# A change to a kernel

A Trainium2 kernel in Tile for eight cores. Each change is traced through the code before it is run; then its result is given, and at the end why.

## The inputs

From the reference program:

~~~python
kernel_name = 'mk_flamingo_gated_d1_seqx_r8_923132'
~~~

The reference program's inputs, by name, type and shape, before any split over the cores:

~~~text
x: bfloat16 [32, 64, 512]
ctx_4096: bfloat16 [32, 64, 512]
mask_1x1xSxS2_ff0: bfloat16 [1, 1, 64, 64]
g_xattn: bfloat16 [1]
g_ffn: bfloat16 [1]
L0_xattn_Wq: bfloat16 [4096, 512]
L0_xattn_Wk: bfloat16 [1024, 512]
L0_xattn_Wv: bfloat16 [1024, 512]
L0_xattn_Wo: bfloat16 [512, 4096]
L0_xattn_q_norm_w: bfloat16 [128]
L0_xattn_k_norm_w: bfloat16 [128]
L0_ffn_gate_w: bfloat16 [16, 512]
L0_ffn_w_gate_up: bfloat16 [16, 256, 512]
L0_ffn_w_down: bfloat16 [16, 512, 128]
L0_ffn_shared_w_gate_up: bfloat16 [1024, 512]
L0_ffn_shared_w_down: bfloat16 [512, 512]
~~~

## The kernel

This version passes the check below.

~~~python
from concourse import mybir
from concourse.masks import make_identity
import concourse.bass as bass
from concourse.libnrt import ArmIdentity
from concourse.kernels.custom_comms.operand import get_peer_info
BF = mybir.dt.bfloat16
F32 = mybir.dt.float32
FH = mybir.dt.float16
ALU = mybir.AluOpType
ACT = mybir.ActivationFunctionType
AX = mybir.AxisListType
PSUM = bass.MemoryType.PSUM
def input_shard_spec():
    C = ("core_a", "core_b", "hbm")
    return {
        "x": (C, None, None),
        "ctx_4096": (C, None, None),
        "L0_xattn_Wq": (C, None),
        "L0_xattn_Wv": (C, None),
        "L0_xattn_Wo": (None, C),
        "L0_ffn_w_gate_up": (C, None, None),
        "L0_ffn_w_down": (C, None, None),
        "L0_ffn_shared_w_gate_up": (C, None),
        "L0_ffn_shared_w_down": (C, None),
    }
def kernel(tc, ins, outs):
    nc = tc.nc
    out = outs[0]
    x, ctx = ins["x"], ins["ctx_4096"]
    Wq, Wk, Wv, Wo = (ins["L0_xattn_" + n] for n in ("Wq", "Wk", "Wv", "Wo"))
    GU, DN = ins["L0_ffn_w_gate_up"], ins["L0_ffn_w_down"]
    SGU, SD, GW = ins["L0_ffn_shared_w_gate_up"], ins["L0_ffn_shared_w_down"], ins["L0_ffn_gate_w"]
    mask = ins["mask_1x1xSxS2_ff0"]
    groups = [list(range(8))]
    NG = 8
    with (
        tc.sbuf_pool(name="per", bufs=1) as per,
        tc.sbuf_pool(name="wk", bufs=2) as wk,
        tc.tile_pool(name="psA", bufs=2, space=PSUM) as psA,
        tc.tile_pool(name="psB", bufs=1, space=PSUM) as psB,
    ):
        early_cm = tc.sbuf_pool(name="early", bufs=1)
        early = early_cm.__enter__()
        ctx_n = early.tile([128, 2, 512], BF, name="ctx_n")
        x_n = per.tile([128, 2, 512], BF, name="x_n")
        wq_n = early.tile([128, 4, 512], BF, name="wq_n")
        wk_n = early.tile([128, 4, 512], BF, name="wk_n")
        wks_n = early.tile([64, 512], BF, name="wks_n")
        wv_n = early.tile([128, 512], BF, name="wv_n")
        wo_n = early.tile([128, 4, 512], BF, name="wo_n")
        gu_n = early.tile([128, 4, 512], BF, name="gu_n")
        dn_n = early.tile([128, 2, 4, 128], BF, name="dn_n")
        sgu_n = early.tile([128, 512], BF, name="sgu_n")
        sd_n = early.tile([64, 512], BF, name="sd_n")
        gw_n = early.tile([16, 512], BF, name="gw_n")
        maskt = per.tile([128, 64], BF, name="maskt")
        nw = per.tile([128, 2], BF, name="nw")
        gts = per.tile([128, 2], BF, name="gts")
        ctx_r = ctx[:, :, :].rearrange("(t b) s d -> (b s) t d", b=2)
        x_r = x[:, :, :].rearrange("(t b) s d -> (b s) t d", b=2)
        wk_r = Wk[:, :].rearrange("(a p) f -> p a f", p=128)
        wq_r = Wq[:, :].rearrange("(a p) f -> p a f", p=128)
        pid = nc.scalar.partition_id()
        nc.scalar.dma_start(out=wks_n[:], in_=Wk[bass.ds(pid * 64 + 512, 64), :])
        nc.sync.dma_start(out=ctx_n[:], in_=ctx_r)
        nc.sync.dma_start(out=wk_n[:, 0:2, :], in_=wk_r[:, 0:2, :])
        nc.sync.dma_start(out=wv_n[:], in_=Wv[:, :])
        nc.sync.dma_start(out=wk_n[:, 2:4, :], in_=wk_r[:, 2:4, :])
        nc.sync.dma_start(out=wq_n[:, 0:2, :], in_=wq_r[:, 0:2, :])
        nc.sync.dma_start(out=x_n[:], in_=x_r)
        ET = mybir.EngineType
        order_cm = tc.manual_schedule(engines={ET.PE, ET.Activation, ET.DVE, ET.Pool})
        order_cm.__enter__()
        ident = per.tile([128, 128], BF, name="ident")
        make_identity(nc, ident[:])
        ones1 = per.tile([128, 1], BF, name="ones1")
        nc.vector.memset(ones1[:], 1.0)
        zer = early.tile([128, 512], BF, name="zer")
        nc.vector.memset(zer[:], 0.0)
        mhalf = per.tile([128, 8], F32, name="mhalf")
        nc.vector.memset(mhalf[:], -0.5)
        identh = per.tile([128, 128], FH, name="identh")
        nc.vector.tensor_copy(out=identh[:], in_=ident[:])
        iota = per.tile([128, 16], F32, name="iota")
        nc.gpsimd.iota(iota[:], [[1, 16]], base=0, channel_multiplier=0, allow_small_or_imprecise_dtypes=True)
        ptz = [per.tile([128, 4, 128], FH, name=f"ptz{i}") for i in range(2)]
        rot = [0]
        inatt = []
        def big(shape, dt, name):
            if inatt:
                rot[0] = (rot[0] + 1) % 4 if inatt[0] else 2 + (rot[0] + 1) % 2
                if rot[0] < 2:
                    return psB.tile(shape, dt, name=name, tag=f"acc{rot[0]}")
                return psB.tile(shape, dt, name=name, tag="op", bufs=2)
            rot[0] = (rot[0] + 1) % 6
            if rot[0] < 2:
                return psA.tile(shape, dt, name=name, tag="big")
            if rot[0] < 4:
                return psB.tile(shape, dt, name=name, tag="op", bufs=2)
            return psB.tile(shape, dt, name=name, tag=("sp", "pt")[rot[0] - 4])
        def evac(out_ap, in_ap, eng):
            if eng == "v":
                return nc.vector.tensor_copy(out=out_ap, in_=in_ap)
            return nc.scalar.copy(out=out_ap, in_=in_ap)
        def tr4(dst, src, eng, dt=BF, rows=128):
            ps = big([128, 4, rows], dt, "ps_tr")
            for kb in range(4):
                nc.tensor.transpose(ps[:, kb, :], src[:, kb * 128:(kb + 1) * 128], (ident if dt == BF else identh)[0:rows, 0:rows])
            return evac(dst, ps[:], eng)
        def tr8(T, col, srcs, eng, dt=BF, tag=None):
            ps = psB.tile([128, 2, 4, 128], dt, name="ps_tr", tag=tag) if tag else big([128, 2, 4, 128], dt, "ps_tr")
            for a in range(2):
                for kb in range(4):
                    nc.tensor.transpose(ps[:, a, kb, :], srcs[a][:, kb * 128:(kb + 1) * 128], (ident if dt == BF else identh)[:])
            return evac(T[:, :, col:col + 256].rearrange("p k (a f) -> p a k f", f=128), ps[:], eng)
        wq_t = [early.tile([128, 4, 256], BF, name=f"wq_t{h}") for h in range(2)]
        wo_t = [early.tile([128, 2, 512], BF, name=f"wo_t{h}") for h in range(2)]
        wv_t = early.tile([128, 4, 128], BF, name="wv_t")
        gu_t = per.tile([128, 4, 512], BF, name="gu_t")
        m_t = per.tile([128, 1792], BF, name="m_t")
        wq_all = [per.tile([128, 8, 4, 256], BF, name=f"wq_all{h}") for h in range(2)]
        wo_all = [per.tile([128, 8, 2, 512], BF, name=f"wo_all{h}") for h in range(2)]
        wkT = early.tile([128, 4, 512], BF, name="wkT")
        wkT1 = early.tile([128, 8, 4, 64], BF, name="wkT1")
        wks_t = early.tile([128, 4, 64], BF, name="wks_t")
        wvT = early.tile([128, 8, 4, 128], BF, name="wvT")
        ctxT = early.tile([128, 4, 256], BF, name="ctxT")
        xT = per.tile([128, 4, 256], FH, name="xT")
        gT = per.tile([128, 4, 16], BF, name="gT")
        def gather(cc, dst, src, sem):
            return cc.remote_dma_broadcast_einops(dst, src, remote_sem=sem, repeat="R p f -> S p R f")
        def prep_wq(h):
            for a in range(2):
                g = tr4(wq_t[h][:, :, a * 128:(a + 1) * 128], wq_n[:, 2 * h + a, :], "vs"[a])
            return g
        def prep_wo(h, engs="vs"):
            for j in range(2):
                ps = big([128, 4, 128], BF, "ps_wo")
                for a in range(4):
                    nc.tensor.transpose(ps[:, a, :], wo_n[:, a, (2 * h + j) * 128:(2 * h + j + 1) * 128], ident[:])
                g = evac(wo_t[h][:, j, :], ps[:].rearrange("p a f -> p (a f)"), engs[j])
            return g
        def after(load, dep):
            tc.add_manual_dep(load.ins, dep.ins.name, mybir.DependencyInfo(mybir.DependencyClass.Sync, mybir.DependencyReason.DATA), reason="dma queue order")
        cc_cm = tc.collective(replica_groups=groups, shared_outs=[wq_all[0][:], wq_all[1][:], wo_all[0][:], wo_all[1][:], wvT[:], wkT1[:]], sems=6)
        cc = cc_cm.__enter__()
        def send(i, dst, src):
            inc = gather(cc, dst, src, cc.sems[i])
            cc.wait_inc(cc.sems[i], inc, acquire=[dst])
        def send_wq(h):
            send((0, 2)[h], wq_all[h][:].rearrange("p r k f -> p r (k f)"), wq_t[h][:].rearrange("p k f -> p (k f)"))
        def send_wo(h):
            send(3 + h, wo_all[h][:].rearrange("p r h f -> p r (h f)"), wo_t[h][:].rearrange("p h f -> p (h f)"))
        def warm(n):
            junk = psB.tile([128, 512], F32, name="junk", tag="sp")
            for _ in range(n):
                nc.tensor.matmul(junk[:], zer[:, 0:128], zer[:], start=True, stop=True)
        def ln_stats(src):
            st = wk.tile([128, 6], F32, name="st")
            mv = wk.tile([128, 2], F32, name="mv")
            rs = wk.tile([128, 1], F32, name="rs")
            nc.vector.bn_stats(out=st[:], in_=src)
            nc.vector.bn_aggr(out=mv[:], in_=st[:])
            nc.vector.tensor_scalar(out=rs[:], in0=mv[:, 1:2], scalar1=1e-5, scalar2=None, op0=ALU.add)
            nc.gpsimd.tensor_tensor(out=rs[:], in0=rs[:], in1=mhalf[:, 0:1], op=ALU.pow)
            return mv, rs
        def ln_apply(src, dst, mvrs):
            mv, rs = mvrs
            return nc.vector.tensor_scalar(out=dst, in0=src, scalar1=mv[:, 0:1], scalar2=rs[:], op0=ALU.subtract, op1=ALU.mult)
        def ln_lo(src, hi_part, mvrs, lo):
            mv, rs = mvrs
            f = wk.tile([128, 512], F32, name="lnf")
            nc.vector.tensor_scalar(out=f[:], in0=src, scalar1=mv[:, 0:1], scalar2=rs[:], op0=ALU.subtract, op1=ALU.mult)
            nc.gpsimd.tensor_tensor(out=lo, in0=f[:], in1=hi_part, op=ALU.subtract)
        xh = per.tile([128, 2, 512], FH, name="xh")
        wqk = per.tile([128, 1], F32, name="wqk")
        kT = per.tile([128, 8, 256], FH, name="kT")
        v_sb = per.tile([128, 2, 1024], FH, name="v_sb")
        kh = early.tile([128, 2, 1024], FH, name="kh")
        ksq = early.tile([128, 512], F32, name="ksq")
        kss = early.tile([128, 2, 8], F32, name="kss")
        kps = {}
        def k_mm(half, t):
            kp = psB.tile([128, 512], F32, name="kp", tag="op" if half else f"acc{t}", bufs=2 if half else None)
            for kb in range(4):
                w, o = (wkT1[:, :, kb, :], kp[:].rearrange("p (r f) -> p r f", r=8)) if half else (wkT[:, kb, :], kp[:])
                nc.tensor.matmul(o, ctxT[:, kb, t * 128:(t + 1) * 128], w, start=kb == 0, stop=kb == 3)
            kps[half, t] = kp
        def k_sq2(half):
            for t in range(2):
                for g in range(4):
                    nc.scalar.activation(out=ksq[:, g * 128:(g + 1) * 128], in_=kps[half, t][:, g * 128:(g + 1) * 128], func=ACT.Square, accum_out=kss[:, t, half * 4 + g:half * 4 + g + 1])
            ks = kss[:, :, half * 4:half * 4 + 4]
            nc.vector.tensor_scalar(out=ks, in0=ks, scalar1=1.0 / 128, scalar2=1e-5, op0=ALU.mult, op1=ALU.add)
            nc.gpsimd.tensor_tensor(out=ks, in0=ks, in1=mhalf[:].rearrange("p (t g) -> p t g", t=2), op=ALU.pow)
        def k_sq(half, t):
            kp = kps[half, t]
            for g in range(4):
                nc.scalar.activation(out=ksq[:, g * 128:(g + 1) * 128], in_=kp[:, g * 128:(g + 1) * 128], func=ACT.Square, accum_out=kss[:, t, half * 4 + g:half * 4 + g + 1])
            gs = slice(half * 4, half * 4 + 4)
            nc.vector.tensor_scalar(out=kss[:, t, gs], in0=kss[:, t, gs], scalar1=1.0 / 128, scalar2=1e-5, op0=ALU.mult, op1=ALU.add)
            nc.gpsimd.tensor_tensor(out=kss[:, t, gs], in0=kss[:, t, gs], in1=mhalf[:, 0:4], op=ALU.pow)
        def k_norm(half, t):
            hs = slice(half * 512, half * 512 + 512)
            gs = slice(half * 4, half * 4 + 4)
            return nc.vector.tensor_tensor(
                out=kh[:, t, hs].rearrange("p (g f) -> p g f", f=128),
                in0=kps[half, t][:].rearrange("p (g f) -> p g f", f=128),
                in1=kss[:, t, gs].unsqueeze(2).broadcast_to([128, 4, 128]), op=ALU.mult)
        def k_tr(half, t, name="ps_k"):
            gs = slice(half * 4, half * 4 + 4)
            ps = psB.tile([128, 4, 128], FH, name=name, tag="op" if half else f"acc{t}", bufs=2 if half else None)
            for g in range(4):
                nc.tensor.transpose(ps[:, g, :], kh[:, t, (half * 4 + g) * 128:(half * 4 + g + 1) * 128], identh[:])
            nc.vector.tensor_scalar(out=kT[:, gs, t * 128:(t + 1) * 128], in0=ps[:], scalar1=wqk[:], scalar2=None, op0=ALU.mult)
        def ffn_gu(a, eng):
            tr8(gu_t, a * 256, [gu_n[:, 2 * a, :], gu_n[:, 2 * a + 1, :]], eng)
        def ffn_dn(eng):
            ps = big([128, 8, 128], BF, "ps_dn")
            for e in range(2):
                for a in range(4):
                    nc.tensor.transpose(ps[:, e * 4 + a, :], dn_n[:, e, a, :], ident[:])
            evac(m_t[:, 768:1792].rearrange("p (a f) -> p a f", a=8), ps[:], eng)
        def v_proj(half, t, eng):
            hs = slice(half * 512, half * 512 + 512)
            vp = psB.tile([128, 512], F32, name="vp", tag=("sp", "pt")[t]) if half else psA.tile([128, 512], F32, name="vp", tag="big")
            for kb in range(4):
                nc.tensor.matmul(vp[:].rearrange("p (r f) -> p r f", r=4), ctxT[:, kb, t * 128:(t + 1) * 128], wvT[:, half * 4:half * 4 + 4, kb, :], start=kb == 0, stop=kb == 3)
            evac(v_sb[:, t, hs], vp[:], eng)
        warm(5)
        tr8(ctxT, 0, [ctx_n[:, 0, :], ctx_n[:, 1, :]], "v")
        def wk_tr(a, eng):
            tr4(wkT[:, :, a * 128:(a + 1) * 128], wk_n[:, a, :], eng)
        wk_tr(0, "s")
        wk_tr(1, "v")
        gate0 = tr4(wks_t[:], wks_n[:], "v", rows=64)
        send(5, wkT1[:].rearrange("p r k f -> p r (k f)"), wks_t[:].rearrange("p k f -> p (k f)"))
        with nc.allow_non_contiguous_dma(reason="tiny"):
            for c, n in enumerate(("q", "k")):
                after(nc.sync.dma_start(out=nw[:, c:c + 1], in_=ins[f"L0_xattn_{n}_norm_w"][:].unsqueeze(1)), gate0)
        tr4(wv_t[:], wv_n[:], "s")
        send(1, wvT[:].rearrange("p r k f -> p r (k f)"), wv_t[:].rearrange("p k f -> p (k f)"))
        wk_tr(2, "v")
        wk_tr(3, "s")
        prep_wq(0)
        send_wq(0)
        mvrs = [ln_stats(x_n[:, t, :]) for t in range(2)]
        for t in range(2):
            gate = ln_apply(x_n[:, t, :], xh[:, t, :], mvrs[t])
        mask2 = mask[:, :, :, :].rearrange("a b q k -> (a b q) k")
        with nc.allow_non_contiguous_dma(reason="tiny"):
            for d in (
                nc.sync.dma_start(out=wq_n[:, 2:4, :], in_=wq_r[:, 2:4, :]),
                nc.sync.dma_start(out=wo_n[:], in_=Wo[:, :].rearrange("(a p) f -> p a f", p=128)),
                nc.sync.dma_start(out=maskt[0:64, :], in_=mask2),
                nc.sync.dma_start(out=maskt[64:128, :], in_=mask2),
                nc.sync.dma_start(out=gts[:, 0:1], in_=ins["g_xattn"][:].unsqueeze(0).broadcast_to([128, 1])),
                nc.sync.dma_start(out=gts[:, 1:2], in_=ins["g_ffn"][:].unsqueeze(0).broadcast_to([128, 1])),
                nc.sync.dma_start(out=gu_n[:], in_=GU[:, :, :].rearrange("e (a p) f -> p (e a) f", p=128)),
            ):
                after(d, gate)
        k_mm(0, 0)
        k_mm(0, 1)
        k_sq2(0)
        nc.vector.tensor_tensor(out=wqk[:], in0=nw[:, 0:1], in1=nw[:, 1:2], op=ALU.mult)
        k_mm(1, 0)
        k_mm(1, 1)
        tr8(xT, 0, [xh[:, 0, :], xh[:, 1, :]], "v", dt=FH)
        k_sq2(1)
        v_proj(0, 0, "s")
        k_norm(0, 0)
        k_norm(0, 1)
        v_proj(0, 1, "v")
        v_proj(1, 0, "s")
        k_norm(1, 0)
        k_norm(1, 1)
        k_tr(0, 0)
        k_tr(0, 1)
        v_proj(1, 1, "s")
        k_tr(1, 0)
        k_tr(1, 1)
        oT = per.tile([128, 32, 256], FH, name="oT")
        acc = {}
        st_ = [dict() for _ in range(NG)]
        def hi(i):
            return i // 4, 2 * (i % 4)
        def q_mm(i, hp):
            half, s0 = hi(i)
            qp = psA.tile([128, 2, 256], F32, name="qp", tag="big")
            for j in range(2):
                for kb in range(4):
                    nc.tensor.matmul(qp[:, j, :], wq_all[half][:, s0 + hp, kb, j * 128:(j + 1) * 128], xT[:, kb, :], start=kb == 0, stop=kb == 3)
            st_[i]["qp", hp] = qp
        def q_ev(i, hp):
            d = st_[i]
            if hp == 0:
                d["q"] = wk.tile([128, 4, 4, 64], FH, name="q_sb")
                d["q2"] = wk.tile([128, 4, 4, 64], BF, name="q2")
            qv = d["qp", hp][:].rearrange("p j (b s) -> p j b s", s=64)
            qo = d["q"][:, :, hp * 2:hp * 2 + 2, :].rearrange("p b j s -> p j b s")
            return (nc.vector.tensor_copy if hp else nc.scalar.copy)(out=qo, in_=qv)
        def q_sq(i, hp):
            d = st_[i]
            nc.scalar.activation(out=d["q2"][:, :, hp * 2:hp * 2 + 2, :], in_=d["q"][:, :, hp * 2:hp * 2 + 2, :], func=ACT.Square)
        def s_mm(i):
            d = st_[i]
            _, s0 = hi(i)
            d["ssq"] = ssq = psB.tile([128, 8], F32, name="ssq", tag="acc1" if i > 2 else "pt")
            d["sp"] = sp = psB.tile([128, 8, 64], F32, name="sp", tag="sp")
            for hp in range(2):
                for b in range(4):
                    n = hp * 4 + b
                    nc.tensor.matmul(ssq[:, n:n + 1], d["q2"][:, b, hp * 2:hp * 2 + 2, :].rearrange("p j s -> p (j s)"), ones1[:], start=True, stop=True)
            for hp in range(2):
                for b in range(4):
                    n = hp * 4 + b
                    nc.tensor.matmul(sp[:, n, :], d["q"][:, b, hp * 2:hp * 2 + 2, :].rearrange("p j s -> p (j s)"), kT[:, s0 + hp, b * 64:(b + 1) * 64], start=True, stop=True)
        def bsl(t):
            return slice(0, 4) if t is None else slice(2 * t, 2 * t + 2)
        def hb(ap):
            return ap.rearrange("p (h b) -> p h b", b=4)
        def hbk(ap):
            return ap.rearrange("p (h b) k -> p h b k", b=4)
        def c_tiles(i):
            d = st_[i]
            if "rq" not in d:
                d["rq"] = wk.tile([128, 8], F32, name="rq")
                d["t1"] = wk.tile([128, 8, 64], F32, name="t1")
                d["nm"] = wk.tile([128, 8], F32, name="nm")
                d["ex"] = wk.tile([128, 8, 64], FH, name="ex")
                d["sm"] = wk.tile([128, 8], F32, name="sm")
                d["pr"] = wk.tile([128, 8, 64], FH, name="pr")
            return d
        def c_rq(i, t=None):
            d = c_tiles(i)
            rq, bs = hb(d["rq"][:])[:, :, bsl(t)], bsl(t)
            nc.vector.tensor_scalar(out=rq, in0=hb(d["ssq"][:])[:, :, bs], scalar1=128e-5, scalar2=None, op0=ALU.add)
            nc.gpsimd.tensor_tensor(out=rq, in0=rq, in1=hb(mhalf[:])[:, :, bs], op=ALU.pow)
        def bc(ap, t):
            return hb(ap)[:, :, bsl(t)].unsqueeze(3).broadcast_to([128, 2, 4 if t is None else 2, 64])
        def c_t1(i, t=None, eng=None):
            d = c_tiles(i)
            t1 = hbk(d["t1"][:])[:, :, bsl(t)]
            nc.vector.tensor_tensor(out=t1, in0=hbk(d["sp"][:])[:, :, bsl(t)], in1=bc(d["rq"][:], t), op=ALU.mult)
            (eng or nc.gpsimd).tensor_tensor(out=t1, in0=t1, in1=maskt[:].unsqueeze(1).unsqueeze(1).broadcast_to([128, 2, 4 if t is None else 2, 64]), op=ALU.add)
        def c_max(i, t=None):
            d = c_tiles(i)
            nc.vector.tensor_reduce(out=hb(d["nm"][:])[:, :, bsl(t)], in_=hbk(d["t1"][:])[:, :, bsl(t)], axis=AX.X, op=ALU.max)
        def c_sub(i, t=None, eng=None):
            d = c_tiles(i)
            t1 = hbk(d["t1"][:])[:, :, bsl(t)]
            (eng or nc.gpsimd).tensor_tensor(out=t1, in0=t1, in1=bc(d["nm"][:], t), op=ALU.subtract)
        def c_exp(i, t=None):
            d = c_tiles(i)
            nc.scalar.activation(out=hbk(d["ex"][:])[:, :, bsl(t)], in_=hbk(d["t1"][:])[:, :, bsl(t)], func=ACT.Exp)
        def c_sum(i, t=None):
            d = c_tiles(i)
            sm = hb(d["sm"][:])[:, :, bsl(t)]
            nc.vector.tensor_reduce(out=sm, in_=hbk(d["ex"][:])[:, :, bsl(t)], axis=AX.X, op=ALU.add)
        def c_rcp(i):
            sm = st_[i]["sm"]
            nc.vector.reciprocal(out=sm[:], in_=sm[:])
        def c_prm(i, t=None):
            d = c_tiles(i)
            nc.vector.tensor_tensor(out=hbk(d["pr"][:])[:, :, bsl(t)], in0=hbk(d["ex"][:])[:, :, bsl(t)], in1=bc(d["sm"][:], t), op=ALU.mult)
        def pt_mm(i, t=None):
            d = st_[i]
            tl = range(2) if t is None else [t]
            pt = psB.tile([128, 2, 2, 128], FH, name="pt", tag="pt")
            for tt in tl:
                for hp in range(2):
                    nc.tensor.transpose(pt[:, tt, hp, :], hbk(d["pr"][:])[:, hp, 2 * tt:2 * tt + 2, :].rearrange("p b k -> p (b k)"), identh[:])
            d["pt"] = pt
        def z_ev(i):
            pt, z = st_[i]["pt"], ptz[i % 2]
            nc.scalar.copy(out=z[:], in_=pt[:].rearrange("p t hp f -> p (t hp) f"))
        def pv_mm(i):
            _, s0 = hi(i)
            z = ptz[i % 2]
            ops = [psB.tile([128, 2, 4, 64], F32, name="op_", tag="op", bufs=2) for _ in range(2)]
            st_[i]["op"] = ops
            for t in range(2):
                for hp in range(2):
                    for b in range(2):
                        pp = slice(b * 64, b * 64 + 64)
                        nc.tensor.matmul(ops[b][:, t, 2 * hp:2 * hp + 2, :], v_sb[pp, t, (s0 + hp) * 128:(s0 + hp + 1) * 128], z[pp, 2 * t + hp, :].rearrange("p (j s) -> p j s", s=64), start=True, stop=True)
        def o_ev(i, bl=(0, 1), eng="s"):
            for b in bl:
                dst = oT[:, i * 4:i * 4 + 4, :].rearrange("p h (t b s) -> p b t h s", t=2, b=2)[:, b]
                evac(dst, st_[i]["op"][b][:], eng)
        def o_mm(t, i, j0=0, j1=4):
            half, s0 = hi(i)
            if t not in acc:
                acc[t] = psB.tile([128, 512], F32, name=f"at{t}", tag=f"acc{t}")
            for j in range(j0, j1):
                hd = i * 4 + j
                nc.tensor.matmul(acc[t][:], oT[:, hd, t * 128:(t + 1) * 128], wo_all[half][:, s0 + j // 2, j % 2, :], start=hd == 0, stop=hd == 31)
        late_ = {}
        def open_ffn():
            cc_cm.__exit__(None, None, None)
            early_cm.__exit__(None, None, None)
            late_["cm"] = tc.tile_pool(name="late", bufs=1, reuse_waits="tile")
            late_["p"] = late_["cm"].__enter__()
            late_["gu"] = gu_all = late_["p"].tile([128, 8, 4, 512], BF, name="gu_all")
            late_["m"] = m_all = late_["p"].tile([128, 8, 1792], BF, name="m_all")
            with tc.collective(replica_groups=groups, shared_outs=[gu_all[:], m_all[:]], sems=2, stream="ffn") as c2:
                inc2 = gather(c2, gu_all[:].rearrange("p r k f -> p r (k f)"), gu_t[:].rearrange("p k f -> p (k f)"), c2.sems[0])
                inc3 = gather(c2, m_all[:], m_t[:], c2.sems[1])
                c2.wait_inc(c2.sems[0], inc2, acquire=[gu_all[:]])
                c2.wait_inc(c2.sems[1], inc3, acquire=[m_all[:]])
        inatt.append(0)
        rot[0] = 0
        tg = per.tile([128, 2], F32, name="tg")
        q_mm(0, 0)
        q_ev(0, 0)
        q_mm(0, 1)
        q_ev(0, 1)
        q_sq(0, 0)
        inatt[0] = 1
        gate2 = prep_wq(1)
        send_wq(1)
        with nc.allow_non_contiguous_dma(reason="tiny"):
            for d in (
                nc.sync.dma_start(out=dn_n[:], in_=DN[:, :, :].rearrange("e (a p) f -> p e a f", p=128)),
                nc.sync.dma_start(out=sgu_n[:], in_=SGU[:, :]),
                nc.sync.dma_start(out=sd_n[:], in_=SD[:, :]),
                nc.sync.dma_start(out=gw_n[:], in_=GW[:, :]),
            ):
                after(d, gate2)
        q_sq(0, 1)
        q_mm(1, 0)
        q_ev(1, 0)
        s_mm(0)
        c_rq(0)
        q_mm(1, 1)
        q_ev(1, 1)
        q_sq(1, 0)
        c_t1(0, eng=nc.vector)
        q_sq(1, 1)
        q_mm(2, 0)
        q_ev(2, 0)
        prep_wo(0, "ss")
        s_mm(1)
        c_rq(1)
        c_max(0)
        c_sub(0, eng=nc.vector)
        send_wo(0)
        q_sq(2, 0)
        q_mm(2, 1)
        q_ev(2, 1)
        c_exp(0)
        q_sq(2, 1)
        c_t1(1, eng=nc.vector)
        prep_wo(1, "ss")
        send_wo(1)
        q_mm(3, 0)
        s_mm(2)
        c_rq(2)
        c_sum(0)
        c_rcp(0)
        c_prm(0)
        q_ev(3, 0)
        ffn_gu(0, "s")
        for i in range(3, NG):
            j1, j2, j3 = i - 1, i - 2, i - 3
            c_max(j2)
            c_sub(j2)
            if i > 4:
                c_sum(j3)
                c_rcp(j3)
                c_prm(j3)
            if i == 3:
                c_t1(j1)
                q_sq(i, 0)
                ffn_gu(1, "s")
                q_mm(i, 1)
                q_ev(i, 1)
                pt_mm(j3)
                c_exp(j2)
                q_sq(i, 1)
                z_ev(j3)
                ffn_dn("v")
                tr4(m_t[:, 0:512].rearrange("p (k f) -> p k f", k=4), sgu_n[:], "v")
                tr4(m_t[:, 512:768].rearrange("p (k f) -> p k f", k=4), sd_n[:], "v", rows=64)
                tr4(gT[:], gw_n[:], "v", rows=16)
                c_sum(1)
                c_rcp(1)
                c_prm(1)
                q_mm(4, 0)
                q_ev(4, 0)
            else:
                if i > 4:
                    q_mm(i, 0)
                    q_ev(i, 0)
                else:
                    q_mm(i, 1)
                pv_mm(i - 4)
                o_ev(i - 4)
                q_sq(i, 0)
                if i > 4:
                    q_mm(i, 1)
                q_ev(i, 1)
                c_t1(j1, eng=nc.vector)
                pt_mm(j3)
                q_sq(i, 1)
                z_ev(j3)
                c_exp(j2)
                o_mm(0, i - 4)
            s_mm(i)
            c_rq(i)
            if i == 5:
                nc.scalar.activation(out=tg[:], in_=gts[:], func=ACT.Tanh)
                open_ffn()
        late, late_cm, gu_all, m_all = late_["p"], late_["cm"], late_["gu"], late_["m"]
        at = acc
        inatt[0] = 0
        x1 = late.tile([128, 2, 512], F32, name="x1")
        x2h = xh
        x2T = xT
        x2l = late.tile([128, 2, 512], FH, name="x2l")
        x2lT = late.tile([128, 4, 256], FH, name="x2lT")
        cT = late.tile([16, 256], FH, name="cT")
        def ln2_a(t):
            nc.vector.scalar_tensor_tensor(out=x1[:, t, :], in0=at[t][:], scalar=tg[:, 0:1], in1=x_n[:, t, :], op0=ALU.mult, op1=ALU.add)
            return ln_stats(x1[:, t, :])
        def x2_tr(t, src, dst, engs="vs"):
            for h in range(2):
                ps = big([128, 2, 128], FH, "ps_x2")
                for k in range(2):
                    kb = 2 * h + k
                    nc.tensor.transpose(ps[:, k, :], src[:, t, kb * 128:(kb + 1) * 128], identh[:])
                evac(dst[:, 2 * h:2 * h + 2, t * 128:(t + 1) * 128], ps[:], engs[h])
        c_max(6)
        c_sub(6)
        c_sum(5)
        c_rcp(5)
        c_prm(5)
        c_t1(7, eng=nc.vector)
        c_max(7)
        c_sub(7)
        o_mm(1, 0)
        pv_mm(4)
        o_ev(4)
        o_mm(1, 1)
        pt_mm(5)
        c_exp(6)
        z_ev(5)
        c_sum(6)
        c_rcp(6)
        c_prm(6)
        o_mm(1, 2)
        pv_mm(5)
        o_ev(5)
        c_exp(7)
        c_sum(7)
        c_rcp(7)
        c_prm(7)
        o_mm(0, 4)
        pt_mm(6)
        z_ev(6)
        o_mm(1, 3)
        pv_mm(6)
        o_ev(6, eng="v")
        pt_mm(7)
        z_ev(7)
        o_mm(0, 5)
        pv_mm(7)
        o_ev(7, (0,))
        silu_warm = wk.tile([128, 1], F32, name="silu_warm")
        nc.scalar.activation(out=silu_warm[:], in_=mhalf[:, 0:1], func=ACT.Silu)
        o_ev(7, (1,), eng="v")
        o_mm(0, 6)
        o_mm(0, 7)
        mr0 = ln2_a(0)
        ln_apply(x1[:, 0, :], x2h[:, 0, :], mr0)
        for i in range(4, 7):
            o_mm(1, i)
        x2_tr(0, x2h, x2T)
        o_mm(1, 7)
        inatt.clear()
        def router_a(t):
            lp = psB.tile([128, 16], F32, name="lp", tag=f"acc{t}")
            for part in range(2):
                for kb in range(4):
                    nc.tensor.matmul(lp[:], (x2T, x2lT)[part][:, kb, t * 128:(t + 1) * 128], gT[:, kb, :], start=part + kb == 0, stop=part + kb == 4)
            lg = wk.tile([128, 16], F32, name="lg")
            nc.vector.tensor_copy(out=lg[:], in_=lp[:])
            mx = wk.tile([128, 8], F32, name="mx")
            ix = wk.tile([128, 8], mybir.dt.uint32, name="ix")
            ixf = wk.tile([128, 2], F32, name="ixf")
            nc.vector.max(out=mx[:], in_=lg[:])
            dd = wk.tile([128, 1], F32, name="dd")
            nc.vector.tensor_tensor(out=dd[:], in0=mx[:, 0:1], in1=mx[:, 1:2], op=ALU.subtract)
            nc.scalar.activation(out=dd[:], in_=dd[:], func=ACT.Tanh, scale=0.5)
            nc.vector.max_index(out=ix[:], in_max=mx[:], in_values=lg[:])
            nc.vector.tensor_copy(out=ixf[:], in_=ix[:, 0:2])
            w12 = wk.tile([128, 2], F32, name="w12")
            nc.gpsimd.tensor_scalar(out=w12[:, 0:1], in0=dd[:], scalar1=0.5, scalar2=0.5, op0=ALU.mult, op1=ALU.add)
            nc.gpsimd.tensor_scalar(out=w12[:, 1:2], in0=dd[:], scalar1=-0.5, scalar2=0.5, op0=ALU.mult, op1=ALU.add)
            c1 = wk.tile([128, 16], F32, name="c1")
            c2 = wk.tile([128, 16], F32, name="c2")
            cb = wk.tile([128, 16], FH, name="cb")
            nc.gpsimd.tensor_scalar(out=c1[:], in0=iota[:], scalar1=ixf[:, 0:1], scalar2=w12[:, 0:1], op0=ALU.is_equal, op1=ALU.mult)
            nc.gpsimd.tensor_scalar(out=c2[:], in0=iota[:], scalar1=ixf[:, 1:2], scalar2=w12[:, 1:2], op0=ALU.is_equal, op1=ALU.mult)
            nc.gpsimd.tensor_tensor(out=cb[:], in0=c1[:], in1=c2[:], op=ALU.add)
            return cb
        c_dram = [nc.dram_tensor(f"c_dram{t}", [16, 128], FH) for t in range(2)]
        c_all = wo_all[0][:].rearrange("p r h f -> p (r h f)")[:, 0:4096].bitcast(FH).rearrange("p (u e t) -> p u e t", u=2, e=16)
        def router_b(t, cb):
            ts = slice(t * 128, (t + 1) * 128)
            cp = big([16, 128], FH, "cp")
            nc.tensor.transpose(cp[:], cb[:], identh[:])
            nc.vector.tensor_copy(out=cT[:, ts], in_=cp[:])
            nc.sync.dma_start(out=c_dram[t][:, :], in_=cT[:, ts])
            nc.sync.dma_start(out=c_all[:, t], in_=c_dram[t][:, :].unsqueeze(0).broadcast_to([128, 16, 128]))
        wq_flat = [w[:].rearrange("p r k f -> p (r k f)") for w in wq_all]
        acts = wq_flat[1][:, 0:5120].rearrange("p (i t) -> p i t", t=256)
        tms, cbps = {}, {}
        def up(i, t=None):
            ts = slice(0, 256) if t is None else slice(t * 128, t * 128 + 128)
            n = ts.stop - ts.start
            gp = big([128, 2, n], F32, "gp")
            for j in range(2):
                for kb in range(4):
                    if i < 4:
                        w = m_all[:, j * 4 + i, kb * 128:(kb + 1) * 128]
                    else:
                        r, el = (i - 4) // 2, (i - 4) % 2
                        o = el * 256 + j * 128
                        w = gu_all[:, r, kb, o:o + 128]
                    nc.tensor.matmul(gp[:, j, :], w, x2T[:, kb, ts], start=kb == 0, stop=kb == 3)
            sg = wk.tile([128, 256], BF, name="sg", bufs=3)
            nc.scalar.activation(out=sg[:, ts], in_=gp[:, 0, :], func=ACT.Silu)
            nc.vector.tensor_tensor(out=acts[:, i, ts], in0=gp[:, 1, :], in1=sg[:, ts], op=ALU.mult)
        def combine(t, i0, i1):
            ts = slice(t * 128, (t + 1) * 128)
            nc.vector.tensor_tensor(out=acts[:, i0:i1, ts], in0=acts[:, i0:i1, ts], in1=c_all[:, t, i0 - 4:i1 - 4, :], op=ALU.mult)
        mr1 = ln2_a(1)
        up(0, 0)
        up(1, 0)
        up(2, 0)
        ln_apply(x1[:, 1, :], x2h[:, 1, :], mr1)
        for i in range(3, 6):
            up(i, 0)
        x2_tr(1, x2h, x2T, "ss")
        up(6, 0)
        ln_lo(x1[:, 0, :], x2h[:, 0, :], mr0, x2l[:, 0, :])
        up(7, 0)
        up(0, 1)
        up(1, 1)
        up(2, 1)
        up(3, 1)
        x2_tr(0, x2l, x2lT)
        ln_lo(x1[:, 1, :], x2h[:, 1, :], mr1, x2l[:, 1, :])
        up(4, 1)
        cb0 = router_a(0)
        up(5, 1)
        up(6, 1)
        up(7, 1)
        up(8)
        x2_tr(1, x2l, x2lT)
        up(9)
        router_b(0, cb0)
        cb1 = router_a(1)
        up(10)
        up(11)
        up(12)
        router_b(1, cb1)
        for i in range(13, 20):
            up(i)
            if i == 17:
                combine(0, 4, 16)
        combine(0, 16, 20)
        y_bf = wq_flat[1][:, 5120:6144].rearrange("p (t f) -> p t f", t=2)
        pieces = [(0, 0, 256), (0, 256, 256), (1, 0, 256), (1, 256, 256)]
        y_all, o = [], 0
        for _, _, cn in pieces:
            y_all.append(wq_flat[0][:, o:o + 8 * cn].rearrange("p (r f) -> p r f", r=8))
            o += 8 * cn
        out_r = out[:, :, :].rearrange("(r t b) s d -> t (b s) r d", t=2, b=2)
        def down(ps, t, c0, cn):
            for i in range(20):
                if i < 4:
                    r0, rn = c0 // 64, cn // 64
                    w = m_all[:, r0:r0 + rn, 512 + i * 64:512 + (i + 1) * 64]
                    o = ps.rearrange("p (r f) -> p r f", r=rn)
                else:
                    r, el = (i - 4) // 2, (i - 4) % 2
                    w = m_all[:, r, 768 + el * 512 + c0:768 + el * 512 + c0 + cn]
                    o = ps
                nc.tensor.matmul(o, acts[:, i, t * 128:(t + 1) * 128], w, start=i == 0, stop=i == 19)
        at_logical = {a.logical: a.pa for a in (ArmIdentity(k, n=128) for k in range(128))}
        def ship(cc, n, t, c0, cn):
            src = y_bf[:, t, c0:c0 + cn]
            for arm in tc.SwitchCoreId([ET.Pool, ET.SP], n=128):
                rank = arm.logical % 8
                base = arm.logical - rank
                root = at_logical[base]
                if rank:
                    peer = get_peer_info(arm.pa, root)
                    cc.remote_dma(y_all[n][:, rank, :], src, remote_sem=cc.sems[n], pid=root.pnc, routing_id=root.rid, dma_engine_mask=peer.peer_dma_mask)
                else:
                    if n == 0:
                        cc.wait_entry_barrier(synchronizes=[y_all[n]])
                    total = sum(get_peer_info(at_logical[base + r], root).peer_dma_mask.bit_count() for r in range(1, 8))
                    nc.sync.dma_start(out=out_r[t][:, 0, c0:c0 + cn], in_=src)
                    cc.wait_inc(cc.sems[n], total, acquire=[y_all[n]])
                    nc.sync.dma_start(out=out_r[t][:, 1:8, c0:c0 + cn], in_=y_all[n][:, 1:8, :])
        def finish_y(ps, t, c0, cn):
            nc.vector.scalar_tensor_tensor(out=y_bf[:, t, c0:c0 + cn], in0=ps, scalar=tg[:, 1:2], in1=x1[:, t, c0:c0 + cn], op0=ALU.mult, op1=ALU.add)
        with tc.collective(replica_groups=groups, shared_outs=y_all, sems=4, stream="out") as cc:
            for n, (t, c0, cn) in enumerate(pieces):
                yp = psB.tile([128, cn], F32, name="yp", tag=f"acc{n % 2}")
                down(yp[:], t, c0, cn)
                if n == 0:
                    combine(1, 4, 20)
                finish_y(yp[:], t, c0, cn)
                ship(cc, n, t, c0, cn)
        order_cm.__exit__(None, None, None)
        late_cm.__exit__(None, None, None)
~~~

## The check

Each version is built for the chip and then run in the instruction-level simulator with its race detector on. The run must end, and the outputs must be finite and agree with the reference within bounds. A version can fail by a data race, a semaphore race, a deadlock, NaN or inf, wrong values, a read of memory that it has not written, or a refusal by the build. The simulator fills memory that was never written with NaN and refuses most reads of bytes that still belong to an earlier tile. Tile gives a tile its slot at its first write; tiles of one tag take their slots in the order in which the code first writes them, while other ready work may be reordered; a deadlock over slots is found when the kernel is built.

## Change 1, to the kernel above

~~~diff
--- before.py
+++ after.py
@@ -417,16 +417,8 @@
         q_ev(0, 1)
         q_sq(0, 0)
         inatt[0] = 1
-        gate2 = prep_wq(1)
+        prep_wq(1)
         send_wq(1)
-        with nc.allow_non_contiguous_dma(reason="tiny"):
-            for d in (
-                nc.sync.dma_start(out=dn_n[:], in_=DN[:, :, :].rearrange("e (a p) f -> p e a f", p=128)),
-                nc.sync.dma_start(out=sgu_n[:], in_=SGU[:, :]),
-                nc.sync.dma_start(out=sd_n[:], in_=SD[:, :]),
-                nc.sync.dma_start(out=gw_n[:], in_=GW[:, :]),
-            ):
-                after(d, gate2)
         q_sq(0, 1)
         q_mm(1, 0)
         q_ev(1, 0)
@@ -451,7 +443,15 @@
         c_exp(0)
         q_sq(2, 1)
         c_t1(1, eng=nc.vector)
-        prep_wo(1, "ss")
+        gate2 = prep_wo(1, "ss")
+        with nc.allow_non_contiguous_dma(reason="tiny"):
+            for d in (
+                nc.sync.dma_start(out=dn_n[:], in_=DN[:, :, :].rearrange("e (a p) f -> p e a f", p=128)),
+                nc.sync.dma_start(out=sgu_n[:], in_=SGU[:, :]),
+                nc.sync.dma_start(out=sd_n[:], in_=SD[:, :]),
+                nc.sync.dma_start(out=gw_n[:], in_=GW[:, :]),
+            ):
+                after(d, gate2)
         send_wo(1)
         q_mm(3, 0)
         s_mm(2)
@@ -479,10 +479,6 @@
                 c_exp(j2)
                 q_sq(i, 1)
                 z_ev(j3)
-                ffn_dn("v")
-                tr4(m_t[:, 0:512].rearrange("p (k f) -> p k f", k=4), sgu_n[:], "v")
-                tr4(m_t[:, 512:768].rearrange("p (k f) -> p k f", k=4), sd_n[:], "v", rows=64)
-                tr4(gT[:], gw_n[:], "v", rows=16)
                 c_sum(1)
                 c_rcp(1)
                 c_prm(1)
@@ -506,6 +502,12 @@
                 z_ev(j3)
                 c_exp(j2)
                 o_mm(0, i - 4)
+                if i == 4:
+                    inatt[0] = 0
+                    ffn_dn("v")
+                    tr4(m_t[:, 0:512].rearrange("p (k f) -> p k f", k=4), sgu_n[:], "v")
+                    tr4(m_t[:, 512:768].rearrange("p (k f) -> p k f", k=4), sd_n[:], "v", rows=64)
+                    tr4(gT[:], gw_n[:], "v", rows=16)
             s_mm(i)
             c_rq(i)
             if i == 5:
~~~

### Trace

1. Hunks in order.
 - Hunk 1 drops `gate2 =` from `prep_wq(1)` and removes four SP loads into `dn_n`, `sgu_n`, `sd_n`, `gw_n`.
 - Hunk 2 puts the four loads after `prep_wo(1, "ss")`, gated on its last evacuation, and ahead of `send_wo(1)`.
 - Hunk 3 removes from trip i = 3 the transposes that fill `m_t` and `gT` (tags acc0, acc1, op).
 - Hunk 4 puts them in trip i = 4 after `o_mm(0, i - 4)`, with `inatt[0] = 0` first, so `big` picks other tags.

2. Hunk 1. Does a removed name leave a reader behind? `gate2` was read only by the four `after(d, gate2)` calls, which moved with it. `prep_wq(1)` still writes `wq_t[1]`, and `send_wq(1)` still follows it. No reader of the four tiles stands between the old place of the loads and the new one: `prep_wo` reads `wo_n`, and `ffn_gu` reads `gu_n`.

3. Hunk 2, the gate. `prep_wo` ends with `return g`, where `g = evac(wo_t[h][:, j, :], ..., engs[j])`. With "ss" this is the return value of `nc.scalar.copy`. The old `gate2` was also a scalar copy ("vs"[1]), so `dep.ins.name` is the same kind of object. The gate precedes the loads in code.

4. Could the loads on SP form a cycle? The gate needs `wo_n` and, through PE and Activation order, everything earlier: `q_mm(0..2)`, `s_mm(0)`, `s_mm(1)`. `wo_n` is loaded on SP under the earlier `gate` (the `ln_apply` result), which does not depend on the four loads. Nothing before `prep_wo(1)` reads `dn_n`, `sgu_n`, `sd_n` or `gw_n`. The dependency graph therefore runs wo_n load → transposes → copy → four loads → transposes of trip 4, without a back edge. SP is not among the engines of `manual_schedule`, but any legal order puts the `wo_n` load first, since the later loads depend on it through the gate.

5. Does `send_wo(1)`, now after the loads, race with them? It reads `wo_t[1]` and writes `wo_all[1]`; the loads write four other early tiles. Semaphore `cc.sems[4]` and its increment are untouched. The engine behind `gather` and `wait_inc` is not printed, but no data edge joins the two. The order among DMAs does not matter here, because they share no bytes.

6. Hunk 3: trip i = 3 without the block. The order is now `z_ev(0)`, `c_sum(1)`, `c_rcp(1)`, `c_prm(1)`, `q_mm(4, 0)`, `q_ev(4, 0)`, `s_mm(3)`, `c_rq(3)`. None of these reads `m_t` or `gT`. `c_sum(1)` reads `ex` from `c_exp(1)` in the same trip (j2 = 1), which is still earlier. The readers of `m_t` begin with `gather(c2, m_all[:], m_t[:], ...)` in `open_ffn` at i = 5, and `gT` is first read in `router_a`. Both come after trip 4.

7. PSUM tags, by hand. After `rot[0] = 0` and `inatt[0] = 1`: `prep_wq(1)` takes rot 1 (acc1), 2 (op); `prep_wo(0)` takes 3 (op), 0 (acc0); `prep_wo(1)` takes 1 (acc1), 2 (op); `ffn_gu(0)` takes 3 (op); `ffn_gu(1)` takes 0 (acc0). Formerly the block continued with acc1, op, op, acc0. Now `s_mm(3)` takes acc1 for `ssq` ("acc1" if i > 2), whose earlier holder is the first tile of `prep_wo(1)`, evacuated by Activation well before.

8. Trip i = 4. `o_mm(0, 0)` opens `acc[0]` in acc0, where it stays live to `o_mm(0, 7)`. Would a moved transpose land there and wait for ever? `inatt[0]` is 0, so `big` computes `2 + (rot[0] + 1) % 2`: from 0 this gives 3, then 2, 3, 2. All four tiles take tag op; none takes acc0 or acc1. The line `inatt[0] = 0` prevents that cycle.

9. Op slots. At i = 4 `pv_mm(0)` takes both op slots and `o_ev(0)` on Activation reads both, earlier in code. `ffn_dn` takes one slot, the `sgu_n` tile the other. The `sd_n` tile reuses the first after the DVE evacuation of `ffn_dn`; the `gw_n` tile reuses the second after the evacuation of `sgu_n`. `pv_mm(1)` at i = 5 waits for the last two evacuations. Every releasing reader stands earlier in code than the write that needs the slot, and PE, Activation, DVE and Pool keep code order, so no slot cycle forms.

10. Do those engines hold a cross wait? PE runs `pt_mm(1)`, `o_mm(0, 0)`, 8 + 4 + 4 + 4 transposes, then `s_mm(4)`. DVE runs `c_t1(3)`, four evacuations, then `c_rq(4)`. Activation runs `q_sq(4, 1)`, `z_ev(1)`, `c_exp(2)`. `s_mm(4)` needs acc1 released by `c_rq(3)` from trip 3, and sp released by the DVE multiply of `c_t1(3)`, which precedes the evacuations. Each wait points backward in code.

11. Bank size and accumulation. `ffn_dn` uses [128, 8, 128] BF, which is 2048 bytes and one bank; the others use 1024, 512 and 128 bytes. The Trainium skill's PSUM page says a transpose of 2-byte elements clears the bits of its bank and overwrites. The op banks hold no open group at that point: `pv_mm` matmuls each use `start=True, stop=True` and are already evacuated. The open group in acc0 lies in another bank, so its partial sum survives. Row counts 128, 64 and 16 are even and contiguous, as the paired-word write needs.

12. Does `inatt[0] = 0`, left standing, alter later tags? No `big` call occurs in trips 5 to 7, and the code sets `inatt[0] = 0` after the loop anyway. `rot` ends at 2 instead of 0. `x2_tr(0, ...)` then yields 3, 2 from 2, and formerly yielded 3, 2 from 0. After `inatt.clear()` the six-way rotation starts from 2 either way, so the rest is identical.

13. Lifetime of the early tiles. `open_ffn` at i = 5 exits `cc_cm` and `early_cm`, then `late` reuses the bytes with `reuse_waits="tile"`. The transposes reading `dn_n`, `sgu_n`, `sd_n` and `gw_n` are traced in trip 4, ahead of that exit, so they count as accessors whose release the late tiles await. `gu_all` and `m_all`, being remote targets, rest on the same collective entry as before; the last local reader is merely later.

14. Is `m_t` whole? Columns 0:512, 512:768 and 768:1792 are all written in trip 4, on DVE, by the same three expressions. The guard `if i == 4` sits in the `else` arm, which runs for i = 4 to 7, so it executes exactly once. The broadcast has a tracked read of `m_t`.

15. Weighing. No fault was met. The riskiest new access is the transposing into rotating PSUM tiles while `acc[0]` is live in acc0 and `ssq` uses acc1; `inatt[0] = 0` confines them to op, released by `o_ev(0)`. The second risk, early tiles read close to the reuse by `late`, is closed by trip 4 preceding `open_ffn` in trip 5. The forecast is that the version passes.

Verdict before the run: it passes the check (chance of passing: 90 in 100).

### Result

The version passed the check.

## Why change 1 passed

A near version deadlocked:

~~~text
concourse.bass_interp.DeadlockException: Deadlock detected!
Tile ps_tr_744 (needed by I-745, InstMatmult from kernel.py::108) is waiting for a slot of tag 'acc0' of pool 'psB' (bufs=1); all of that tag's slots are held by at0_717.
If the tiles on a line above must be live at the same time, raise bufs= for their tag or give some of them another tag.
Core 0, ins I-746, InstMatmult from kernel.py::108 deadlocked waiting for instruction I-745, InstMatmult from kernel.py::108 to start in instruction I-746
Core 0, ins I-747, InstMatmult from kernel.py::108 deadlocked waiting for instruction I-746, InstMatmult from kernel.py::108 to start in instruction I-747
[cut]
~~~

From that version to this one:

~~~diff
--- before.py
+++ after.py
@@ -504,4 +504,5 @@
                 o_mm(0, i - 4)
                 if i == 4:
+                    inatt[0] = 0
                     ffn_dn("v")
                     tr4(m_t[:, 0:512].rearrange("p (k f) -> p k f", k=4), sgu_n[:], "v")
~~~

The danger point is the four `big` tiles now written while `acc[0]` is open. `o_mm(0, 0)` opens `at0` in tag `acc0` (bufs=1). Its last reader is `ln2_a(0)`, after `o_mm(0, 7)`, and both come later in code than the moved transposes.

With `inatt[0]` still 1, the rotation stands at 0 after `ffn_gu(1)`, so the four tiles take 1, 2, 3, 0: acc1, op, op, acc0. The last, for `gw_n`, needs the bank that `at0` holds. The near version's message shows this: `ps_tr_744` waits for `acc0`, held by `at0_717`, and I-746 and I-747 wait behind it. That it is the `gw_n` tile is recounted, not printed.

The versions differ in `inatt[0] = 0`. It makes `big` compute `2 + (rot[0] + 1) % 2`, giving 3, 2, 3, 2: only op. Those two slots are freed by `o_ev(0)` and the `"v"` evacuations, all earlier in code than the writes needing them. In the kernel before the change the block stood in trip 3, before `o_mm(0, 0)`, so its acc0 tile was evacuated before `at0`. The rule comes from the message and code: a one-slot tag cannot serve a second tile placed, in an engine's held order, between the holder's first write and a later write of the holder on that engine.

The trace in hindsight. The forecast was right. Step 8 decided it: it asked whether a moved transpose lands in acc0, and its 3, 2, 3, 2 recounts correctly. Step 7's rotation, step 11's 2048, 1024, 512 and 128 bytes, and step 12's 3, 2 also hold. 

Step 5 left the engine behind `wait_inc` open; the settled fact is that it only declares a count and holds no engine by default. Step 13 rests on lines not printed for `reuse_waits="tile"` and the collective entry, and step 14's tracked read of `m_t` on the unprinted `gather` internals. The pass shows no fault there in the simulator; nothing is settled for the chip (not run).

To carry over. When a block that takes PSUM tiles from a rotating picker is moved past the first write of a long-lived accumulator, recount the rotation at the new place and check that no tile lands on the accumulator's one-slot tag before its last reader in the held engine order.
